# Placement of the softmax-denominator inverse and the division by it in the attention pipeline of a hand-synchronised transformer layer

A Trainium2 kernel in raw Bass, reviewed for correctness before it was run.

## The reference

~~~python
import numpy as np
import jax
import jax.numpy as jnp
def _softmax(x, axis=-1):
    return jax.nn.softmax(x, axis=axis)
def _gelu(x):
    return jax.nn.gelu(x, approximate=True)
def _silu(x):
    return jax.nn.silu(x)
def _sigmoid(x):
    return jax.nn.sigmoid(x)
def _layernorm(x, axis=-1, eps=1e-05):
    m = jnp.mean(x, axis=axis, keepdims=True)
    v = jnp.var(x, axis=axis, keepdims=True)
    return (x - m) / jnp.sqrt(v + eps)
def _scatter_add(tgt, idx, src, axis=0):
    return tgt.at[idx].add(src)
def _segment_sum(src, seg, n):
    return jax.ops.segment_sum(src, seg, n)
kernel_name = 'mk_cond_seq_d1_seqx_r8_cb1afa'
def setup_inputs(seed: int=0):
    np.random.seed(seed)
    _w = jnp.asarray
    def _rec_inputs():
        import jax
        import jax.numpy as jnp
        _rk = jax.random.key(seed)
        x = -0.0002928 + 1 * jax.random.normal(jax.random.fold_in(_rk, 1), (8, 256, 128), jnp.float32)
        _lenS = 256 - jax.random.randint(jax.random.fold_in(_rk, 7), (8,), 0, max(1, 256 // 4) + 1, jnp.int32)
        _lenS2 = 256 - jax.random.randint(jax.random.fold_in(_rk, 8), (8,), 0, max(1, 256 // 4) + 1, jnp.int32)
        cond_1024 = 0.000887014 + 1.03683 * jax.random.normal(jax.random.fold_in(_rk, 11), (8, 128), jnp.float32)
        _validS = jnp.arange(256)[None, :] < _lenS[:, None]
        _validS2 = jnp.arange(256)[None, :] < _lenS2[:, None]
        _causal = jnp.tril(jnp.ones((256, 256), dtype=bool))
        mask_BxS_ik0 = jnp.where(jnp.broadcast_to(_validS[:, :], (8, 256)), 0, 1).astype(jnp.int32)
        return (x, cond_1024, mask_BxS_ik0)
    x, cond_1024, mask_BxS_ik0 = _rec_inputs()
    def _L0_cond_setup():
        import jax, jax.numpy as jnp
        import numpy as np
        EMBED = 128
        HEADS = 16
        HEAD_DIM = EMBED // HEADS
        MLP = 4 * EMBED
        EPS = 1e-06
        def _adaln(x, c, norm_w, scale_w, scale_b, shift_w, shift_b):
            sc = jax.nn.silu(c)
            shift = sc @ shift_w.T + shift_b
            scale = jnp.clip(sc @ scale_w.T + scale_b + 1.0, 0.1, 10.0)
            norm = jnp.maximum(jnp.linalg.norm(x, axis=-1, keepdims=True) * x.shape[-1] ** (-0.5), EPS)
            h = x / norm * norm_w
            return h * scale[:, None, :] + shift[:, None, :]
        def _attention(x, attention_mask, qkv_w, proj_w, proj_b):
            B, N, C = x.shape
            qkv = (x @ qkv_w.T).reshape(B, N, 3, HEADS, HEAD_DIM)
            q = qkv[:, :, 0].transpose(0, 2, 1, 3)
            k = qkv[:, :, 1].transpose(0, 2, 1, 3)
            v = qkv[:, :, 2].transpose(0, 2, 1, 3)
            attn = jnp.einsum('bhnd,bhmd->bhnm', q, k) * HEAD_DIM ** (-0.5)
            mask = attention_mask[:, None, None, :]
            attn = jnp.where(mask == 0, -jnp.inf, attn)
            all_inf = jnp.all(attn == -jnp.inf, axis=-1, keepdims=True)
            attn = jnp.where(all_inf, 0.0, attn)
            p = jax.nn.softmax(attn, axis=-1)
            out = jnp.einsum('bhnm,bhmd->bhnd', p, v).transpose(0, 2, 1, 3).reshape(B, N, C)
            return out @ proj_w.T + proj_b
        def _mlp(x, w1, b1, w2, b2):
            h = x @ w1.T + b1
            x1, x2 = jnp.split(h, 2, axis=-1)
            return jax.nn.silu(x1) * x2 @ w2.T + b2
        key = jax.random.key(seed)
        ks = jax.random.split(key, 16)
        B, N, C = (2, 256, EMBED)
        x = jax.random.normal(ks[0], (B, N, C), dtype=jnp.float32)
        c = jax.random.normal(ks[1], (B, C), dtype=jnp.float32)
        attention_mask = jax.random.randint(ks[2], (B, N), 0, 2, dtype=jnp.int32)
        s = 0.02
        params = {'norm_w': jnp.ones((C,), jnp.float32), 'scale_w': s * jax.random.normal(ks[3], (C, C), jnp.float32), 'scale_b': s * jax.random.normal(ks[4], (C,), jnp.float32), 'shift_w': s * jax.random.normal(ks[5], (C, C), jnp.float32), 'shift_b': s * jax.random.normal(ks[6], (C,), jnp.float32), 'qkv_w': s * jax.random.normal(ks[7], (3 * C, C), jnp.float32), 'proj_w': s * jax.random.normal(ks[8], (C, C), jnp.float32), 'proj_b': s * jax.random.normal(ks[9], (C,), jnp.float32), 'mlp_w1': s * jax.random.normal(ks[10], (2 * MLP, C), jnp.float32), 'mlp_b1': s * jax.random.normal(ks[11], (2 * MLP,), jnp.float32), 'mlp_w2': s * jax.random.normal(ks[12], (C, MLP), jnp.float32), 'mlp_b2': s * jax.random.normal(ks[13], (C,), jnp.float32)}
        return {'x': x, 'c': c, 'attention_mask': attention_mask, **params}
    _L0_cond_all = _L0_cond_setup()
    _L0_cond_in = {k: v for k, v in _L0_cond_all.items() if k in ('norm_w', 'scale_w', 'scale_b', 'shift_w', 'shift_b', 'qkv_w', 'proj_w', 'proj_b', 'mlp_w1', 'mlp_b1', 'mlp_w2', 'mlp_b2')}
    del _L0_cond_all
    return {'x': x, 'cond_1024': cond_1024, 'mask_BxS_ik0': mask_BxS_ik0, 'L0_cond_norm_w': _L0_cond_in['norm_w'], 'L0_cond_scale_w': _L0_cond_in['scale_w'], 'L0_cond_scale_b': _L0_cond_in['scale_b'], 'L0_cond_shift_w': _L0_cond_in['shift_w'], 'L0_cond_shift_b': _L0_cond_in['shift_b'], 'L0_cond_qkv_w': _L0_cond_in['qkv_w'], 'L0_cond_proj_w': _L0_cond_in['proj_w'], 'L0_cond_proj_b': _L0_cond_in['proj_b'], 'L0_cond_mlp_w1': _L0_cond_in['mlp_w1'], 'L0_cond_mlp_b1': _L0_cond_in['mlp_b1'], 'L0_cond_mlp_w2': _L0_cond_in['mlp_w2'], 'L0_cond_mlp_b2': _L0_cond_in['mlp_b2']}
def reference(x, cond_1024, mask_BxS_ik0, L0_cond_norm_w, L0_cond_scale_w, L0_cond_scale_b, L0_cond_shift_w, L0_cond_shift_b, L0_cond_qkv_w, L0_cond_proj_w, L0_cond_proj_b, L0_cond_mlp_w1, L0_cond_mlp_b1, L0_cond_mlp_w2, L0_cond_mlp_b2):
    import jax
    import jax.numpy as jnp
    def _L0_cond_ref(x, c, attention_mask, norm_w, scale_w, scale_b, shift_w, shift_b, qkv_w, proj_w, proj_b, mlp_w1, mlp_b1, mlp_w2, mlp_b2):
        import jax, jax.numpy as jnp
        import numpy as np
        EMBED = 128
        HEADS = 16
        HEAD_DIM = EMBED // HEADS
        MLP = 4 * EMBED
        EPS = 1e-06
        def _adaln(x, c, norm_w, scale_w, scale_b, shift_w, shift_b):
            sc = jax.nn.silu(c)
            shift = sc @ shift_w.T + shift_b
            scale = jnp.clip(sc @ scale_w.T + scale_b + 1.0, 0.1, 10.0)
            norm = jnp.maximum(jnp.linalg.norm(x, axis=-1, keepdims=True) * x.shape[-1] ** (-0.5), EPS)
            h = x / norm * norm_w
            return h * scale[:, None, :] + shift[:, None, :]
        def _attention(x, attention_mask, qkv_w, proj_w, proj_b):
            B, N, C = x.shape
            qkv = (x @ qkv_w.T).reshape(B, N, 3, HEADS, HEAD_DIM)
            q = qkv[:, :, 0].transpose(0, 2, 1, 3)
            k = qkv[:, :, 1].transpose(0, 2, 1, 3)
            v = qkv[:, :, 2].transpose(0, 2, 1, 3)
            attn = jnp.einsum('bhnd,bhmd->bhnm', q, k) * HEAD_DIM ** (-0.5)
            mask = attention_mask[:, None, None, :]
            attn = jnp.where(mask == 0, -jnp.inf, attn)
            all_inf = jnp.all(attn == -jnp.inf, axis=-1, keepdims=True)
            attn = jnp.where(all_inf, 0.0, attn)
            p = jax.nn.softmax(attn, axis=-1)
            out = jnp.einsum('bhnm,bhmd->bhnd', p, v).transpose(0, 2, 1, 3).reshape(B, N, C)
            return out @ proj_w.T + proj_b
        def _mlp(x, w1, b1, w2, b2):
            h = x @ w1.T + b1
            x1, x2 = jnp.split(h, 2, axis=-1)
            return jax.nn.silu(x1) * x2 @ w2.T + b2
        x = x + _attention(_adaln(x, c, norm_w, scale_w, scale_b, shift_w, shift_b), attention_mask, qkv_w, proj_w, proj_b)
        x = x + _mlp(_adaln(x, c, norm_w, scale_w, scale_b, shift_w, shift_b), mlp_w1, mlp_b1, mlp_w2, mlp_b2)
        return x
    x = _L0_cond_ref(x, cond_1024, mask_BxS_ik0, L0_cond_norm_w, L0_cond_scale_w, L0_cond_scale_b, L0_cond_shift_w, L0_cond_shift_b, L0_cond_qkv_w, L0_cond_proj_w, L0_cond_proj_b, L0_cond_mlp_w1, L0_cond_mlp_b1, L0_cond_mlp_w2, L0_cond_mlp_b2)
    return x
_drawn_inputs = setup_inputs
def setup_inputs(seed=0):
    import zlib
    import numpy as np
    out = dict(_drawn_inputs(seed))
    spreads = {'L0_cond_norm_w': (1.0, 0.6)}
    factors = {'cond_1024': 7.546,
     'L0_cond_scale_w': 8.0,
     'L0_cond_scale_b': 8.0,
     'L0_cond_shift_w': 7.469,
     'L0_cond_shift_b': 8.0,
     'L0_cond_qkv_w': 4.901,
     'L0_cond_proj_w': 4.794,
     'L0_cond_mlp_w1': 4.266,
     'L0_cond_mlp_b1': 25.884,
     'L0_cond_mlp_w2': 4.269,
     'L0_cond_mlp_b2': 176.32,
     'L0_cond_proj_b': 39.035}
    for name, (base, spread) in spreads.items():
        noise = np.random.default_rng([zlib.crc32(name.encode()), seed]).standard_normal(out[name].shape)
        drawn = base * np.exp(spread * noise) if base else spread * noise
        out[name] = jnp.asarray(drawn.astype(out[name].dtype))
    for name, factor in factors.items():
        out[name] = (out[name] * factor).astype(out[name].dtype)
    return out
~~~

## The kernel before

This version deadlocked:

~~~text
DeadlockException: Deadlock detected!
simulate(): machine quiescent with 6 timeline(s) still parked — deadlock:
  core 0 I-1831: parked on SemWait { wait: SyncWait { sync_type: semaphore, id: 143, ant_name: Some("s_b"), wait_mode: sem_ge_imm, wait_value: Some(25), wait_reg: None }, receive_overhead_ns: 4 }
  core 0 I-197: parked on SemWait { wait: SyncWait { sync_type: semaphore, id: 146, ant_name: Some("s_od"), wait_mode: sem_ge_imm, wait_value: Some(6), wait_reg: None }, receive_overhead_ns: 0 }
  core 0 I-2356: parked on SemWait { wait: SyncWait { sync_type: semaphore, id: 118, ant_name: Some("s_rec"), wait_mode: sem_ge_imm, wait_value: Some(2), wait_reg: None }, receive_overhead_ns: 7 }
  core 0 I-2358: parked on DeviceAcquire { device: Engine { engine: DVE, component: WAIT_STAGE }, role: OTHER, parts: DeviceParts { mask: 65535, mode: 0 } }
  core 0 I-346: parked on SemWait { wait: SyncWait { sync_type: semaphore, id: 139, ant_name: Some("s_ad"), wait_mode: sem_ge_imm, wait_value: Some(74), wait_reg: None }, receive_overhead_ns: 8 }
  core 0 I-926: parked on SemWait { wait: SyncWait { sync_type: semaphore, id: 139, ant_name: Some("s_ad"), wait_mode: sem_ge_imm, wait_value: Some(72), wait_reg: None }, receive_overhead_ns: 12 }
  Core 0: ACT waits for PE, PE waits for DVE, DVE waits for ACT.
[cut]
~~~

~~~python
from contextlib import ExitStack
import concourse.bass as bass
from concourse import mybir
F32 = mybir.dt.float32
BF16 = mybir.dt.bfloat16
I32 = mybir.dt.int32
U32 = mybir.dt.uint32
ALU = mybir.AluOpType
ACT = mybir.ActivationFunctionType
AX = mybir.AxisListType
C = 128
B, N = 8, 256
TOK = B * N
H, D = 16, 8
MLP = 4 * C
G = H // 2
CH = 512
NC = TOK // CH
BC = CH // N
KT = N // 128
VW = D + 1
EPS = 1e-6
MASKED = -float(2 ** 100)
ONES_BF16 = 0x3F803F80
RUNS = [(0, 3), (3 * D, 2), (5 * D, 1)]
ROW_MASK = 6 * D
ROW_MAX = ROW_MASK + 1
HALVES = 2 * B
UNITS = B * G
MT = MLP // C
LATE = 4
V_NORM, V_SCALE_B, V_SHIFT_B, V_PROJ_B, V_B2, V_B1 = 0, 1, 2, 3, 4, 5
NVEC = V_B1 + 2 * MLP // C
def unit_item(u):
    return 2 * u + (max(u, 1) - 1) // 4
def turn_item(k):
    return min(2 * (4 * k + 5), 2 * UNITS) + k
def build(nc, x_t, c_t, mask, vecs, scale_wt, shift_wt, qkv_wt, proj_wt, w1_t, w2_t, out_t):
    q_parts = nc.dram_tensor("q_parts", [H, 3, D, TOK], BF16).ap()
    k_parts = nc.dram_tensor("k_parts", [H, 3, D, TOK], BF16).ap()
    o_rows = nc.dram_tensor("o_rows", [B, H, 32, N], F32).ap()
    ctx = ExitStack()
    with ctx:
        def sb(name, shape, dt=F32):
            return ctx.enter_context(nc.sbuf_tensor(name, shape, dt))
        def sem(name):
            return ctx.enter_context(nc.semaphore(name))
        x_sb = sb("x_sb", [C, TOK])
        c_sb = sb("c_sb", [C, B])
        vec = sb("vec", [C, NVEC])
        mask_sb = sb("mask_sb", [B, N], I32)
        scale_w = sb("scale_w", [C, C])
        shift_w = sb("shift_w", [C, C])
        qkv_w = sb("qkv_w", [C, 3 * C])
        proj_w = sb("proj_w", [C, C])
        w1 = sb("w1", [C, 2 * MLP])
        w2 = sb("w2", [C, MT, C])
        mean_w = sb("mean_w", [C, C])
        ones = sb("ones", [B, C])
        ident = sb("ident", [C, C], BF16)
        eye8 = sb("eye8", [B, B])
        ones_row = sb("ones_row", [1, CH], BF16)
        sig = sb("sig", [C, B])
        cond = sb("cond", [C, B])
        gain = sb("gain", [C, B])
        shift = sb("shift", [C, B])
        half_b1 = sb("half_b1", [C, MT])
        valid = sb("valid", [B, N])
        any_valid = sb("any_valid", [B, 1])
        any_diag = sb("any_diag", [B, B])
        mask_add = sb("mask_add", [B, N], BF16)
        any_all = sb("any_all", [C, B])
        sq = sb("sq", [C, 2, CH])
        rs = sb("rs", [C, NC, CH])
        xn = sb("xn", [C, 2, CH])
        h = sb("h", [C, 2, CH])
        o_den = sb("o_den", [C, NC, CH])
        rest = sb("rest", [C, 2, 2, CH])
        parts = sb("parts", [C, 2, 2, 3, CH], BF16)
        v_all = sb("v_all", [C, B, KT, H, VW])
        k_stack = sb("k_stack", [C, NC, G, CH], BF16)
        q_stack = [sb(f"q_stack{p}", [C, NC, G, CH], BF16) for p in range(2)]
        neg_max = sb("neg_max", [C, 2, KT, 2, G // 2])
        max_parts = sb("max_parts", [C, 2, KT, 2, 2, G // 2], BF16)
        max_rows = sb("max_rows", [2 * G, 2, N], BF16)
        p_exp = sb("p_exp", [C, 4, 2, KT, N])
        o_sb = sb("o_sb", [C, 2, CH])
        o_num = sb("o_num", [C, NC, CH])
        y = rest.rearrange("p c i t -> p (c i) t")
        sq2, rs2 = sq, parts.rearrange("p c i j t -> p (c i j t)").bitcast(F32)[:, 0:NC * CH].rearrange("p (c t) -> p c t", c=NC)
        free = k_stack[:, 0:NC - 1, :, :].rearrange("p c g t -> p (c g t)").bitcast(F32)\
                                         .rearrange("p (s t) -> p s t", t=CH)
        xn2 = h2 = free[:, 0:NC, :]
        x1_half, th, gated, silu = free[:, 4:6, :], free[:, 6:8, :], free[:, 8:11, :], xn
        out_sb = o_num
        bank = ctx.enter_context(nc.psum_tensor("bank", [C, 8, CH], F32))
        s_in = sem("s_in")
        s_x = [sem(f"s_x{c}") for c in range(NC)]
        s_wa = sem("s_wa")
        s_wb = sem("s_wb")
        s_const = sem("s_const")
        s_fill = sem("s_fill")
        s_sig = sem("s_sig")
        s_cond = sem("s_cond")
        s_small = sem("s_small")
        s_tab = sem("s_tab")
        s_sq = sem("s_sq")
        s_ss = sem("s_ss")
        s_rs = sem("s_rs")
        s_inv = sem("s_inv")
        s_inv2 = sem("s_inv2")
        s_rec = sem("s_rec")
        s_xn = sem("s_xn")
        s_mid = sem("s_mid")
        s_h = sem("s_h")
        s_qk = sem("s_qk")
        s_v = sem("s_v")
        s_part0 = [sem("s_part0_q"), sem("s_part0_k")]
        s_rest = [sem("s_rest_q"), sem("s_rest_k")]
        s_v_out = sem("s_v_out")
        s_split = [sem("s_split_q"), sem("s_split_k")]
        s_pw = [sem(f"s_pw{i}") for i in range(2)]
        s_stack = [sem(f"s_stack{c}") for c in range(NC)]
        s_zero = sem("s_zero")
        s_a = sem("s_a")
        s_ad = sem("s_ad")
        s_mp = sem("s_mp")
        s_mr = [sem(f"s_mr{i}") for i in range(2)]
        s_b = sem("s_b")
        s_e = sem("s_e")
        s_pv = sem("s_pv")
        s_od = sem("s_od")
        s_ow = [sem(f"s_ow{i}") for i in range(2)]
        s_or = [sem(f"s_or{c}") for c in range(NC)]
        s_on = sem("s_on")
        s_proj = sem("s_proj")
        s_y = sem("s_y")
        s_sq2 = sem("s_sq2")
        s_ss2 = sem("s_ss2")
        s_rs2 = sem("s_rs2")
        s_xn2 = sem("s_xn2")
        s_h2 = sem("s_h2")
        s_w1 = sem("s_w1")
        s_th = sem("s_th")
        s_silu = sem("s_silu")
        s_gated = sem("s_gated")
        s_w2 = sem("s_w2")
        s_out = sem("s_out")
        s_store = sem("s_store")
        block = ctx.enter_context(nc.Block())
        def stack_row(par, r):
            return 64 * par + r
        @block.sync
        def _(sp):
            sp.dma_start(x_sb[:, 0:CH], x_t[:, 0:CH]).then_inc(s_x[0], 16)
            sp.dma_start(c_sb[:, :], c_t).then_inc(s_in, 16)
            sp.dma_start(vec[:, :], vecs).then_inc(s_in, 16)
            sp.dma_start(mask_sb[:, :], mask).then_inc(s_in, 16)
            sp.dma_start(x_sb[:, CH:2 * CH], x_t[:, CH:2 * CH]).then_inc(s_x[1], 16)
            sp.dma_start(scale_w[:, :], scale_wt).then_inc(s_wa, 16)
            sp.dma_start(shift_w[:, :], shift_wt).then_inc(s_wa, 16)
            sp.dma_start(qkv_w[:, :], qkv_wt).then_inc(s_wa, 16)
            for c in range(2, NC):
                sp.dma_start(x_sb[:, c * CH:(c + 1) * CH], x_t[:, c * CH:(c + 1) * CH]).then_inc(s_x[c], 16)
            sp.dma_start(proj_w[:, :], proj_wt).then_inc(s_wb, 16)
            sp.dma_start(w1[:, :], w1_t).then_inc(s_wb, 16)
            sp.dma_start(w2[:, :, :], w2_t).then_inc(s_wb, 16)
            for c in range(NC):
                for i, scratch in enumerate((q_parts, k_parts)):
                    sp.wait_ge(s_split[i], 2 * (c + 1))
                    for j in range(3):
                        sp.dma_start(scratch[:, j, :, c * CH:(c + 1) * CH],
                                     parts[:, c % 2, i, j, :]).then_inc(s_pw[c % 2], 16)
                sp.wait_ge(s_pw[c % 2], 96 * (c // 2 + 1))
                if c == 0:
                    sp.wait_ge(s_tab, 6)
                sp.wait_ge(s_fill, 3 * (c + 1))
                for par in range(2):
                    for first, n in RUNS:
                        for stack, scratch, j in ((k_stack, k_parts, 3 - n), (q_stack[par], q_parts, 0)):
                            rows = scratch.rearrange("(g r) j d t -> r (j d) g t", r=2)
                            sp.dma_start(stack[stack_row(par, first):stack_row(par, first + n * D), c, :, :],
                                         rows[par, j * D:(j + n) * D, :, c * CH:(c + 1) * CH]).then_inc(s_stack[c], 16)
                    r = stack_row(par, ROW_MASK)
                    for i in range(BC):
                        b = BC * c + i
                        sp.dma_start(k_stack[r:r + 1, c, :, i * N:(i + 1) * N],
                                     mask_add[b:b + 1, :].unsqueeze(1).to_broadcast([1, G, N])).then_inc(s_stack[c], 16)
                    sp.dma_start(q_stack[par][r:r + 1, c, :, :],
                                 ones_row[:, :].unsqueeze(1).to_broadcast([1, G, CH])).then_inc(s_stack[c], 16)
            for k in range(HALVES):
                b, half = divmod(k, 2)
                sp.wait_ge(s_od, k + 1)
                dst = o_rows[b, 8 * half:8 * half + 8, :, :].rearrange("(q j) r t -> (j r) q t", j=4)
                sp.dma_start(dst, o_sb[:, k % 2, :].rearrange("r (q t) -> r q t", q=2)).then_inc(s_ow[k % 2], 16)
                if half:
                    for i in range(2):
                        sp.wait_ge(s_ow[i], 16 * (b + 1))
                    c, at = divmod(b, BC)
                    sp.dma_start(o_num[:, c, at * N:(at + 1) * N], o_rows[b, :, 0:D, :]).then_inc(s_or[c], 16)
                    sp.dma_start(o_den[:, c, at * N:(at + 1) * N],
                                 o_rows[b, :, D:D + 1, :].to_broadcast([H, D, N])).then_inc(s_or[c], 16)
            for c in range(NC):
                sp.wait_ge(s_out, c + 1)
                sp.dma_start(out_t[:, c * CH:(c + 1) * CH], out_sb[:, c, :]).then_inc(s_store, 16)
            sp.wait_ge(s_store, 16 * NC)
        @block.gpsimd
        def _(pool):
            nc.gpsimd.memset(mean_w[:, :], 1.0 / C).then_inc(s_const, 1)
            nc.gpsimd.memset(ident[:, :], 0.0).then_inc(s_const, 1)
            nc.gpsimd.memset(eye8[:, :], 0.0).then_inc(s_const, 1)
            pool.wait_ge(s_const, 3)
            nc.gpsimd.affine_select(out=eye8[:, :], in_=eye8[:, :], compare_op=ALU.not_equal, fill=1.0, base=0,
                                    pattern=[[-1, B]], channel_multiplier=1).then_inc(s_const, 1)
            nc.gpsimd.affine_select(out=ident[:, :], in_=ident[:, :], compare_op=ALU.not_equal, fill=1.0, base=0,
                                    pattern=[[-1, C]], channel_multiplier=1).then_inc(s_const, 1)
            nc.gpsimd.memset(ones[:, :], 1.0).then_inc(s_const, 1)
            nc.gpsimd.memset(ones_row[:, :], 1.0).then_inc(s_const, 1)
            nc.gpsimd.memset(v_all[:, :, :, :, D:VW], 1.0).then_inc(s_const, 1)
            def fill(c):
                for stack, word in ((k_stack, ONES_BF16), (q_stack[0], 0), (q_stack[1], 0)):
                    nc.gpsimd.memset(stack[:, c, :, :].rearrange("p g t -> p (g t)").bitcast(U32), word)\
                      .then_inc(s_fill, 1)
            def last_part(c):
                pool.wait_ge(s_mid, c + 1)
                nc.gpsimd.tensor_tensor(parts[:, c % 2, 1, 0, :], rest[:, c % 2, 1, :], parts[:, c % 2, 1, 1, :],
                                        ALU.subtract).then_inc(s_split[1], 2)
            fill(0)
            for c in range(NC):
                last_part(c)
                if c + 1 < NC:
                    fill(c + 1)
            for k in range(HALVES):
                pool.wait_ge(s_ad, unit_item(4 * k + 3) + 2)
                if k >= 2:
                    pool.wait_ge(s_a, turn_item(k - 2) + 1)
                neg = neg_max[:, k % 2, :, :, :]
                nc.gpsimd.tensor_copy(max_parts[:, k % 2, :, :, 0, :], neg).then_inc(s_mp, 1)
                pool.wait_ge(s_mp, 2 * k + 1)
                nc.gpsimd.tensor_tensor(max_parts[:, k % 2, :, :, 1, :], neg, max_parts[:, k % 2, :, :, 0, :],
                                        ALU.subtract).then_inc(s_mp, 1)
                pool.wait_ge(s_ad, turn_item(k) + 1)
                c, at = divmod(k // 2, BC)
                for par in range(2):
                    r = stack_row(par, ROW_MAX)
                    pool.dma_start(q_stack[par][r:r + 2, c, 4 * (k % 2):4 * (k % 2) + 4, at * N:(at + 1) * N],
                                   max_rows[8 * par:8 * par + 8, k % 2, :]).then_inc(s_mr[k % 2], 16)
        @block.tensor
        def _(pe):
            pe.wait_ge(s_wa, 48)
            pe.wait_ge(s_cond, 2)
            nc.tensor.matmul(bank[:, 0, 0:B], scale_w[:, :], cond[:, :], start=True, stop=True)
            nc.tensor.matmul(bank[:, 1, 0:B], shift_w[:, :], cond[:, :], start=True, stop=True).then_inc(s_small, 1)
            pe.wait_ge(s_const, 6)
            pe.wait_ge(s_tab, 5)
            nc.tensor.matmul(bank[:, 2, 0:B], ones[:, :], any_diag[:, :], start=True, stop=True).then_inc(s_small, 1)
            def mean_square(c):
                pe.wait_ge(s_sq, c + 1)
                if c >= 2:
                    pe.wait_ge(s_rs, c - 1)
                nc.tensor.matmul(bank[:, 3 + c % 2, :], mean_w[:, :], sq[:, c % 2, :],
                                 start=True, stop=True).then_inc(s_ss, 1)
            def qkv(c):
                pe.wait_ge(s_h, BC * (c + 1))
                for i in range(2):
                    if c >= 1:
                        pe.wait_ge(s_rest[i], (BC, 1)[i] * c)
                    nc.tensor.matmul(bank[:, 5 + i, :], qkv_w[:, i * C:(i + 1) * C], h[:, c % 2, :],
                                     start=True, stop=True).then_inc(s_qk, 1)
                if c >= 1:
                    pe.wait_ge(s_v_out, c)
                for t in range(CH // C):
                    mm = nc.tensor.matmul(bank[:, 7, t * C:(t + 1) * C], h[:, c % 2, t * C:(t + 1) * C],
                                          qkv_w[:, 2 * C:3 * C], start=True, stop=True)
                mm.then_inc(s_v, 1)
            def query_scores(u):
                b, g = divmod(u, G)
                c, at = b // BC, (b % BC) * N
                if u % (BC * G) == 0:
                    pe.wait_ge(s_stack[c], 16 * 18)
                for par in range(2):
                    n = unit_item(u) + par
                    if n >= 2:
                        pe.wait_ge(s_ad, n - 1)
                    for t in range(KT):
                        mm = nc.tensor.matmul(bank[:, n % 2, t * N:(t + 1) * N],
                                              q_stack[par][:, c, g, at + t * 128:at + (t + 1) * 128],
                                              k_stack[:, c, g, at:at + N],
                                              start=True, stop=True)
                    mm.then_inc(s_a, 1)
            def turn_maxima(k):
                n = turn_item(k)
                pe.wait_ge(s_ad, n - 1)
                pe.wait_ge(s_mp, 2 * (k + 1))
                for t in range(KT):
                    mm = nc.tensor.transpose(bank[0:2 * G, n % 2, t * 64:(t + 1) * 64].bitcast(BF16),
                                             max_parts[:, k % 2, t, :, :, :].rearrange("p r j g -> p (r j g)"),
                                             ident[:, :])
                mm.then_inc(s_a, 1)
            def key_scores(u):
                b, g = divmod(u, G)
                c, at = b // BC, (b % BC) * N
                if g % 4 == 0:
                    k = u // 4
                    pe.wait_ge(s_mr[k % 2], 32 * (k // 2 + 1))
                if u >= 2:
                    pe.wait_ge(s_e, u - 1)
                for t in range(KT):
                    for par in range(2):
                        mm = nc.tensor.matmul(bank[:, 2 + 2 * (u % 2) + par, t * N:(t + 1) * N],
                                              k_stack[:, c, g, at + t * 128:at + (t + 1) * 128],
                                              q_stack[par][:, c, g, at:at + N],
                                              start=True, stop=True)
                mm.then_inc(s_b, 1)
            def p_times_v(q):
                b, g = divmod(2 * q, G)
                k = q // 2
                pe.wait_ge(s_e, 2 * q + 2)
                if q == 0:
                    pe.wait_ge(s_zero, 1)
                if q % 2 == 0 and k >= 2:
                    pe.wait_ge(s_od, k - 1)
                for t in range(KT):
                    for j in range(4):
                        mm = nc.tensor.matmul(bank[32 * j:32 * j + VW, 6 + k % 2, (q % 2) * N:(q % 2 + 1) * N],
                                              v_all[:, b, t, 2 * g + j, :],
                                              p_exp[:, (2 * q + j // 2) % 4, j % 2, t, :],
                                              start=(t == 0), stop=(t == KT - 1), tile_position=(0, 32 * j))
                mm.then_inc(s_pv, 1)
            def project(c):
                pe.wait_ge(s_on, c + 1)
                if c == 0:
                    pe.wait_ge(s_wb, 48)
                if c == 2:
                    pe.wait_ge(s_y, 1)
                if c == 3:
                    pe.wait_ge(s_rs2, 2)
                nc.tensor.matmul(bank[:, c % 2 if c < 3 else 0, :], proj_w[:, :], o_num[:, c, :],
                                 start=True, stop=True).then_inc(s_proj, 1)
            def mean_square_2(c):
                pe.wait_ge(s_sq2, c + 1)
                if c < 2:
                    pe.wait_ge(s_y, c + 2)
                else:
                    pe.wait_ge(s_rs2, 2 * c - 3)
                nc.tensor.matmul(bank[:, (c + 1) % 2 if c < 3 else 1, :], mean_w[:, :], sq2[:, c % 2, :],
                                 start=True, stop=True).then_inc(s_ss2, 1)
            def mlp_in(n):
                c, m = divmod(n, MT)
                if m == 0:
                    pe.wait_ge(s_h2, BC * (c + 1))
                if n < 2:
                    pe.wait_ge(s_e, UNITS)
                else:
                    pe.wait_ge(s_gated, n - 1)
                for i in range(2):
                    nc.tensor.matmul(bank[:, 2 + 2 * (n % 2) + i, :], w1[:, i * MLP + m * C:i * MLP + (m + 1) * C],
                                     h2[:, c, :], start=True, stop=True).then_inc(s_w1, 1)
            def mlp_out(n):
                c, m = divmod(n, MT)
                pe.wait_ge(s_gated, n + 1)
                if n == 0:
                    pe.wait_ge(s_od, HALVES)
                if m == 0 and c >= 2:
                    pe.wait_ge(s_out, c - 1)
                mm = nc.tensor.matmul(bank[:, 6 + c % 2, :], w2[:, m, :], gated[:, n % 3, :],
                                      start=(m == 0), stop=(m == MT - 1))
                if m == MT - 1:
                    mm.then_inc(s_w2, 1)
            mean_square(0)
            mean_square(1)
            mean_square(2)
            qkv(0)
            mean_square(3)
            qkv(1)
            qkv(2)
            for u in range(4):
                query_scores(u)
            qkv(3)
            for u in range(4, G):
                query_scores(u)
                if u == 4:
                    turn_maxima(0)
            pe.wait_ge(s_const, 8)
            pe.wait_ge(s_v_out, NC)
            for u in range(UNITS):
                if u + G < UNITS:
                    query_scores(u + G)
                if u % 4 == 0 and u < UNITS - 4:
                    turn_maxima(u // 4 + 1)
                key_scores(u)
                if u % 2 == 0 and u >= 2:
                    p_times_v(u // 2 - 1)
                if UNITS - G <= u < UNITS - G + 3:
                    project(u - (UNITS - G))
                if UNITS - G + 3 <= u < UNITS - G + 6:
                    mean_square_2(u - (UNITS - G) - 3)
            p_times_v(UNITS // 2 - 1)
            for n in range(NC * MT):
                mlp_in(n)
                if n >= 1:
                    mlp_out(n - 1)
                if n == LATE:
                    project(NC - 1)
                if n == LATE + 2:
                    mean_square_2(NC - 1)
            mlp_out(NC * MT - 1)
        @block.scalar
        def _(act):
            nc.scalar.preload_act_table_set("natural_log_exp_and_others")
            act.wait_ge(s_in, 48)
            nc.scalar.activation(sig[:, :], c_sb[:, :], ACT.Exp, scale=-1.0).then_inc(s_sig, 1)
            def square(c):
                act.wait_ge(s_x[c], 16)
                if c >= 2:
                    act.wait_ge(s_ss, c - 1)
                nc.scalar.activation(sq[:, c % 2, :], x_sb[:, c * CH:(c + 1) * CH], ACT.Square).then_inc(s_sq, 1)
            def power(t, exponent, s, n):
                nc.scalar.activation(t, t, ACT.Ln).then_inc(s, 1)
                act.wait_ge(s, n)
                nc.scalar.activation(t, t, ACT.Exp, scale=exponent).then_inc(s, 1)
            def inverse_norm(c):
                act.wait_ge(s_rs, c + 1)
                power(rs[:, c, :], -0.5, s_inv, 2 * c + 1)
            def shifted(c):
                for b in range(BC * c, BC * c + BC):
                    at = (b % BC) * N
                    act.wait_ge(s_xn, b + 1)
                    if c >= 2:
                        act.wait_ge(s_v, c - 1)
                    nc.scalar.activation(h[:, c % 2, at:at + N], xn[:, c % 2, at:at + N], ACT.Identity,
                                         bias=shift[:, b:b + 1]).then_inc(s_h, 1)
            def first_parts(c):
                if c >= 2:
                    act.wait_ge(s_pw[c % 2], 96 * (c // 2))
                act.wait_ge(s_qk, 2 * c + 1)
                for i in range(BC):
                    nc.scalar.activation(parts[:, c % 2, 0, 0, i * N:(i + 1) * N], bank[:, 5, i * N:(i + 1) * N],
                                         ACT.Copy, scale=any_all[:, BC * c + i:BC * c + i + 1]).then_inc(s_part0[0], 1)
                act.wait_ge(s_qk, 2 * c + 2)
                nc.scalar.activation(parts[:, c % 2, 1, 2, :], bank[:, 6, :], ACT.Copy).then_inc(s_part0[1], 1)
            def values(c):
                act.wait_ge(s_v, c + 1)
                nc.scalar.activation(v_all[:, BC * c:BC * (c + 1), :, :, 0:D],
                                     bank[:, 7, :].rearrange("p (b t h d) -> p b t h d", b=BC, t=KT, h=H),
                                     ACT.Copy).then_inc(s_v_out, 1)
            square(0)
            square(1)
            inverse_norm(0)
            square(2)
            act.wait_ge(s_tab, 9)
            shifted(0)
            inverse_norm(1)
            square(3)
            shifted(1)
            first_parts(0)
            values(0)
            inverse_norm(2)
            shifted(2)
            first_parts(1)
            values(1)
            inverse_norm(3)
            shifted(3)
            for c in range(2, NC):
                first_parts(c)
                values(c)
            def drain_output(k):
                act.wait_ge(s_pv, 2 * k + 2)
                if k >= 2:
                    act.wait_ge(s_ow[k % 2], 16 * (k // 2))
                nc.scalar.activation(o_sb[:, k % 2, :], bank[:, 6 + k % 2, :], ACT.Copy).then_inc(s_od, 1)
            def inverse_sum(c):
                act.wait_ge(s_or[c], 32 * BC)
                power(o_den[:, c, :], -1.0, s_rec, 2 * c + 1)
            def square_2(c):
                act.wait_ge(s_y, c + 1)
                if c >= 2:
                    act.wait_ge(s_ss2, c - 1)
                nc.scalar.activation(sq2[:, c % 2, :], y[:, c, :], ACT.Square).then_inc(s_sq2, 1)
            def inverse_norm_2(c):
                act.wait_ge(s_rs2, c + 1)
                power(rs2[:, c, :], -0.5, s_inv2, 2 * c + 1)
            def shifted_2(c):
                for b in range(BC * c, BC * c + BC):
                    at = (b % BC) * N
                    act.wait_ge(s_xn2, b + 1)
                    nc.scalar.activation(h2[:, c, at:at + N], xn2[:, c, at:at + N], ACT.Identity,
                                         bias=shift[:, b:b + 1]).then_inc(s_h2, 1)
            for u in range(UNITS):
                act.wait_ge(s_b, u + 1)
                if u >= 4:
                    act.wait_ge(s_pv, u // 2 - 1)
                nc.scalar.activation(p_exp[:, u % 4, :, :, :],
                                     bank[:, 2 + 2 * (u % 2):4 + 2 * (u % 2), :].rearrange("p r (t q) -> p r t q", t=KT),
                                     ACT.Exp, scale=D ** -0.5).then_inc(s_e, 1)
                if u % 4 == 1 and u >= 5:
                    drain_output(u // 4 - 1)
                if u % 16 == 12 and u >= 16:
                    inverse_sum(u // 16 - 1)
                if UNITS - 5 <= u < UNITS - 2:
                    square_2(u - (UNITS - 5))
                if u == UNITS - 1:
                    inverse_norm_2(0)
            drain_output(HALVES - 1)
            shifted_2(0)
            for c in range(1, NC - 1):
                inverse_norm_2(c)
                shifted_2(c)
            for n in range(NC * MT):
                m = n % MT
                act.wait_ge(s_w1, 2 * n + 1)
                if n >= 2:
                    act.wait_ge(s_silu, n - 1)
                nc.scalar.activation(x1_half[:, n % 2, :], bank[:, 2 + 2 * (n % 2), :], ACT.Identity,
                                     bias=half_b1[:, m:m + 1], scale=0.5).then_inc(s_th, 1)
                nc.scalar.activation(th[:, n % 2, :], bank[:, 2 + 2 * (n % 2), :], ACT.Tanh,
                                     bias=half_b1[:, m:m + 1], scale=0.5).then_inc(s_th, 1)
                if n == LATE - 1:
                    inverse_sum(NC - 1)
                if n == LATE + 1:
                    square_2(NC - 1)
                if n == LATE + 3:
                    inverse_norm_2(NC - 1)
                if n == LATE + 4:
                    shifted_2(NC - 1)
        @block.vector
        def _(dve):
            dve.wait_ge(s_in, 48)
            nc.vector.tensor_scalar(half_b1[:, :], vec[:, V_B1:V_B1 + MT], 0.5, None, ALU.mult).then_inc(s_tab, 1)
            nc.vector.tensor_scalar(valid[:, :], mask_sb[:, :], 0.0, None, ALU.not_equal).then_inc(s_tab, 1)
            dve.wait_ge(s_sig, 1)
            nc.vector.tensor_scalar(sig[:, :], sig[:, :], 1.0, None, ALU.add).then_inc(s_tab, 1)
            dve.wait_ge(s_tab, 3)
            nc.vector.tensor_reduce(out=any_valid[:, :], in_=valid[:, :], axis=AX.X, op=ALU.max).then_inc(s_tab, 1)
            dve.wait_ge(s_tab, 4)
            nc.vector.reciprocal(sig[:, :], sig[:, :]).then_inc(s_cond, 1)
            dve.wait_ge(s_cond, 1)
            nc.vector.tensor_tensor(cond[:, :], c_sb[:, :], sig[:, :], ALU.mult).then_inc(s_cond, 1)
            dve.wait_ge(s_const, 5)
            nc.vector.tensor_scalar(any_diag[:, :], eye8[:, :], any_valid[:, :], None, ALU.mult).then_inc(s_tab, 1)
            nc.vector.tensor_scalar(valid[:, :], valid[:, :], 1.0, -MASKED, ALU.subtract, ALU.mult).then_inc(s_cond, 1)
            dve.wait_ge(s_cond, 3)
            nc.vector.tensor_scalar(mask_add[:, :], valid[:, :], any_valid[:, :], None, ALU.mult).then_inc(s_tab, 1)
            dve.wait_ge(s_small, 2)
            nc.vector.tensor_copy(any_all[:, :], bank[:, 2, 0:B]).then_inc(s_tab, 1)
            nc.vector.tensor_scalar(shift[:, :], bank[:, 1, 0:B], vec[:, V_SHIFT_B:V_SHIFT_B + 1], None,
                                    ALU.add).then_inc(s_tab, 1)
            nc.vector.tensor_scalar(gain[:, :], bank[:, 0, 0:B], vec[:, V_SCALE_B:V_SCALE_B + 1], 1.0,
                                    ALU.add, ALU.add).then_inc(s_tab, 1)
            dve.wait_ge(s_tab, 9)
            nc.vector.tensor_scalar(gain[:, :], gain[:, :], 0.1, 10.0, ALU.max, ALU.min).then_inc(s_tab, 1)
            dve.wait_ge(s_tab, 10)
            nc.vector.tensor_scalar(gain[:, :], gain[:, :], vec[:, V_NORM:V_NORM + 1], None, ALU.mult).then_inc(s_tab, 1)
            dve.wait_ge(s_tab, 11)
            def guard(c):
                dve.wait_ge(s_ss, c + 1)
                nc.vector.tensor_scalar(rs[:, c, :], bank[:, 3 + c % 2, :], EPS * EPS, None,
                                        ALU.max).then_inc(s_rs, 1)
            def norm(c):
                dve.wait_ge(s_inv, 2 * c + 2)
                for i in range(BC):
                    b = BC * c + i
                    if c >= 2:
                        dve.wait_ge(s_h, b - 3)
                    nc.vector.scalar_tensor_tensor(out=xn[:, c % 2, i * N:(i + 1) * N],
                                                   in0=x_sb[:, b * N:(b + 1) * N], scalar=gain[:, b:b + 1],
                                                   in1=rs[:, c, i * N:(i + 1) * N],
                                                   op0=ALU.mult, op1=ALU.mult).then_inc(s_xn, 1)
            def split(c):
                q_part, k_part, rest_q, rest_k = parts[:, c % 2, 0, :, :], parts[:, c % 2, 1, :, :], *(
                    rest[:, c % 2, i, :] for i in range(2))
                if c >= 2:
                    dve.wait_ge(s_split[1], 2 * (c - 1))
                dve.wait_ge(s_part0[0], BC * (c + 1))
                for i in range(BC):
                    at = slice(i * N, (i + 1) * N)
                    nc.vector.scalar_tensor_tensor(out=rest_q[:, at], in0=bank[:, 5, at],
                                                   scalar=any_all[:, BC * c + i:BC * c + i + 1], in1=q_part[:, 0, at],
                                                   op0=ALU.mult, op1=ALU.subtract).then_inc(s_rest[0], 1)
                dve.wait_ge(s_part0[1], c + 1)
                nc.vector.tensor_tensor(rest_k, bank[:, 6, :], k_part[:, 2, :], ALU.subtract).then_inc(s_rest[1], 1)
                dve.wait_ge(s_rest[0], BC * (c + 1))
                nc.vector.tensor_copy(q_part[:, 1, :], rest_q).then_inc(s_split[0], 1)
                dve.wait_ge(s_rest[1], c + 1)
                nc.vector.tensor_copy(k_part[:, 1, :], rest_k).then_inc(s_mid, 1)
                dve.wait_ge(s_split[0], 2 * c + 1)
                nc.vector.tensor_tensor(q_part[:, 2, :], rest_q, q_part[:, 1, :], ALU.subtract).then_inc(s_split[0], 1)
            def maxima(u):
                k, g = divmod(u, 4)
                if g == 0 and k >= 2:
                    dve.wait_ge(s_mp, 2 * (k - 1))
                for par in range(2):
                    n = unit_item(u) + par
                    dve.wait_ge(s_a, n + 1)
                    nc.vector.tensor_reduce(out=neg_max[:, k % 2, :, par, g],
                                            in_=bank[:, n % 2, :].rearrange("p (t k) -> p t k", t=KT),
                                            axis=AX.X, op=ALU.max, negate=True).then_inc(s_ad, 1)
            def turned(k):
                n = turn_item(k)
                dve.wait_ge(s_a, n + 1)
                if k >= 2:
                    dve.wait_ge(s_mr[k % 2], 32 * (k // 2))
                nc.vector.tensor_copy(max_rows[:, k % 2, :],
                                      bank[0:2 * G, n % 2, 0:2 * 64].bitcast(BF16)).then_inc(s_ad, 1)
            def over_sum(c):
                dve.wait_ge(s_rec, 2 * c + 2)
                nc.vector.tensor_tensor(o_num[:, c, :], o_num[:, c, :], o_den[:, c, :], ALU.mult).then_inc(s_on, 1)
            def residual(c):
                dve.wait_ge(s_proj, c + 1)
                nc.vector.scalar_tensor_tensor(out=y[:, c, :], in0=bank[:, c % 2 if c < 3 else 0, :],
                                               scalar=vec[:, V_PROJ_B:V_PROJ_B + 1],
                                               in1=x_sb[:, c * CH:(c + 1) * CH], op0=ALU.add, op1=ALU.add).then_inc(s_y, 1)
            def guard_2(c):
                dve.wait_ge(s_ss2, c + 1)
                nc.vector.tensor_scalar(rs2[:, c, :], bank[:, (c + 1) % 2 if c < 3 else 1, :], EPS * EPS, None,
                                        ALU.max).then_inc(s_rs2, 1)
            def norm_2(c):
                dve.wait_ge(s_inv2, 2 * c + 2)
                for i in range(BC):
                    b = BC * c + i
                    nc.vector.scalar_tensor_tensor(out=xn2[:, c, i * N:(i + 1) * N],
                                                   in0=y[:, c, i * N:(i + 1) * N], scalar=gain[:, b:b + 1],
                                                   in1=rs2[:, c, i * N:(i + 1) * N],
                                                   op0=ALU.mult, op1=ALU.mult).then_inc(s_xn2, 1)
            def add_out(c):
                dve.wait_ge(s_w2, c + 1)
                nc.vector.scalar_tensor_tensor(out=out_sb[:, c, :], in0=bank[:, 6 + c % 2, :],
                                               scalar=vec[:, V_B2:V_B2 + 1], in1=y[:, c, :],
                                               op0=ALU.add, op1=ALU.add).then_inc(s_out, 1)
            guard(0)
            guard(1)
            norm(0)
            guard(2)
            norm(1)
            split(0)
            guard(3)
            norm(2)
            split(1)
            norm(3)
            split(2)
            for u in range(4):
                maxima(u)
            split(3)
            dve.wait_ge(s_v_out, NC)
            nc.vector.memset(bank[:, 6:8, :], 0.0).then_inc(s_zero, 1)
            for u in range(4, UNITS):
                maxima(u)
                if u % 4 == 0:
                    turned(u // 4 - 1)
                if u % 16 == 15 and u >= 31:
                    over_sum(u // 16 - 1)
            turned(HALVES - 1)
            for c in range(3):
                residual(c)
            for c in range(3):
                guard_2(c)
            for c in range(3):
                norm_2(c)
            for n in range(NC * MT):
                c, m = divmod(n, MT)
                dve.wait_ge(s_th, 2 * n + 2)
                nc.vector.scalar_tensor_tensor(out=silu[:, n % 2, :], in0=th[:, n % 2, :], scalar=1.0,
                                               in1=x1_half[:, n % 2, :], op0=ALU.add, op1=ALU.mult).then_inc(s_silu, 1)
                dve.wait_ge(s_silu, n + 1)
                dve.wait_ge(s_w1, 2 * n + 2)
                b1 = vec[:, V_B1 + MT + m:V_B1 + MT + m + 1]
                nc.vector.scalar_tensor_tensor(out=gated[:, n % 3, :], in0=bank[:, 3 + 2 * (n % 2), :], scalar=b1,
                                               in1=silu[:, n % 2, :], op0=ALU.add, op1=ALU.mult).then_inc(s_gated, 1)
                if n == LATE - 1:
                    over_sum(NC - 1)
                if n == LATE:
                    residual(NC - 1)
                if n == LATE + 2:
                    guard_2(NC - 1)
                if n == LATE + 3:
                    norm_2(NC - 1)
                if m == 0 and c >= 1:
                    add_out(c - 1)
            add_out(NC - 1)
def kernel(x, cond_1024, mask_BxS_ik0, L0_cond_norm_w, L0_cond_scale_w, L0_cond_scale_b, L0_cond_shift_w,
           L0_cond_shift_b, L0_cond_qkv_w, L0_cond_proj_w, L0_cond_proj_b, L0_cond_mlp_w1, L0_cond_mlp_b1,
           L0_cond_mlp_w2, L0_cond_mlp_b2):
    import numpy as np
    import concourse.bacc as bacc
    from concourse.bass_utils import run_bass_kernel_spmd
    def turned(a):
        return np.ascontiguousarray(np.asarray(a).T)
    vectors = [np.asarray(v).reshape(-1, C) for v in
               (L0_cond_norm_w, L0_cond_scale_b, L0_cond_shift_b, L0_cond_proj_b, L0_cond_mlp_b2, L0_cond_mlp_b1)]
    w2 = np.asarray(L0_cond_mlp_w2).T.reshape(MT, C, C).transpose(1, 0, 2)
    arrays = {
        "x_t": turned(np.asarray(x).reshape(TOK, C)),
        "c_t": turned(cond_1024),
        "mask": np.ascontiguousarray(mask_BxS_ik0),
        "vecs": turned(np.concatenate(vectors, axis=0)),
        "scale_wt": turned(L0_cond_scale_w),
        "shift_wt": turned(L0_cond_shift_w),
        "qkv_wt": turned(L0_cond_qkv_w),
        "proj_wt": turned(L0_cond_proj_w),
        "w1_t": turned(L0_cond_mlp_w1),
        "w2_t": np.ascontiguousarray(w2),
    }
    nc = bacc.Bacc("TRN2", target_bir_lowering=False, num_devices=1)
    args = [nc.dram_tensor(name, a.shape, mybir.dt.from_np(a.dtype), kind="ExternalInput").ap()
            for name, a in arrays.items()]
    out_t = nc.dram_tensor("out_t", (C, TOK), F32, kind="ExternalOutput").ap()
    build(nc, *args, out_t)
    result = run_bass_kernel_spmd(nc, [arrays], core_ids=[0]).results[0]["out_t"]
    return np.ascontiguousarray(result.T).reshape(B, N, C)
~~~

## The change

The kernel computes one conditioned transformer layer in raw Bass, with query scores running eight units ahead of key scores so that row maxima are ready in time. This version moves `inverse_sum(c)` on ScalarE to unit 16(c+1)+7. It moves `over_sum(c)` on VectorE to unit 16(c+2)+1 for the first two chunks and after the last `turned` for the third. VectorE then asks for each reciprocal only when ScalarE is able to have produced it, and the projection and second norm of the first three chunks still overlap the last eight units.

~~~diff
--- before.py
+++ after.py
@@ -494,9 +494,9 @@
                                      bank[:, 2 + 2 * (u % 2):4 + 2 * (u % 2), :].rearrange("p r (t q) -> p r t q", t=KT),
                                      ACT.Exp, scale=D ** -0.5).then_inc(s_e, 1)
                 if u % 4 == 1 and u >= 5:
                     drain_output(u // 4 - 1)
-                if u % 16 == 12 and u >= 16:
+                if u % 16 == 7 and u >= 16:
                     inverse_sum(u // 16 - 1)
                 if UNITS - 5 <= u < UNITS - 2:
                     square_2(u - (UNITS - 5))
                 if u == UNITS - 1:
@@ -646,11 +646,12 @@
             for u in range(4, UNITS):
                 maxima(u)
                 if u % 4 == 0:
                     turned(u // 4 - 1)
-                if u % 16 == 15 and u >= 31:
-                    over_sum(u // 16 - 1)
+                if u % 16 == 1 and u >= 33:
+                    over_sum(u // 16 - 2)
             turned(HALVES - 1)
+            over_sum(2)
             for c in range(3):
                 residual(c)
             for c in range(3):
                 guard_2(c)
~~~

## The check

The check is the build for the chip, then a run in the instruction-level simulator with its race detector on. The run must end, and the outputs must be finite and agree with the reference within bounds. The ways it can end:

A. it passes
B. a data race: two accesses to the same memory (SBUF, PSUM or DRAM) that nothing orders, a PSUM bank conflict among them
C. a semaphore race: a wait that different increments can meet, or an increment or clear that is not ordered with a wait and can change what the wait sees
D. deadlock or hang: instructions wait on each other for ever, whether the build finds the cycle, the simulator stops, or the run times out
E. NaN or inf turns up in an output or on the way
F. wrong values: finite, but they differ from the reference by more than the check allows
G. a read of memory that was never written or still holds another tile's data, or an access out of bounds
H. the build refuses the kernel: no space, an operand or instruction that the hardware rules do not allow, or a check of the builder such as low-precision accumulation
I. the chip stops the program with an error

## The review, before the run

**The old cycle.** VectorE's `maxima(u)` runs eight units ahead of ScalarE's exp. The old `over_sum(0)` after `maxima(31)` needed ScalarE at unit 28, while the tensor engine needed VectorE to go on.

Now `over_sum(0)` follows `maxima(33)`. That unit's scores are issued in PE trip 25, after `key_scores(24)`, so ScalarE can finish unit 23.
- `inverse_sum(0)` at unit 23 needs `s_or[0]` = 64. That needs drains 0 to 3, the last at unit 17, and it needs `s_pv` 8 from `p_times_v(7)` in trip 16.
- Chunk 1: `drain_output(7)` at 33, inverse at 39, division at 49.
- Chunk 2: `drain_output(11)` at 49, inverse at 55, division after `turned(15)`.
- `project(2)` in trip 58 waits for `s_on` 3. `turned(15)` needs `turn_maxima(15)` from trip 56 and turn 13's DMAs, which need only earlier work, so no cycle remains.

**Later waits.**
- `mean_square_2(0)` in trip 59 needs `square_2(0)`, which follows exp 59. `key_scores(59)` is already issued.
- The late chunk resolves in order: inverse at n=3, project at 4, square at 5, mean at 6, inverse norm at 7, shift at 8. Its `s_h2` 8 is needed at n=12.

**Semaphore counts.**
- `s_stack` gets 18 DMAs per chunk and `s_or` four. `s_ow` and `s_mr` are waited for before their slot is used again.
- `s_rec` and `s_inv2` reach 2c+2 in order.

**Reused SBUF.**
- `rs2` over `parts`, `y` over `rest`, and the MLP tiles over `k_stack` chunks 0 to 2 are all written after PE-chained waits.
- `gated` has three slots. `s_w1` for `mlp_in(n)` implies that `mlp_out(n-3)` has finished.
- `o_num` becomes `out_sb` only after `project(c)`.

**PSUM banks 2 to 7.** `s_e`, `s_gated`, `s_od` and `s_out` each cover the previous reader.

**PSUM banks 0 and 1 at the handover to projection.** This is the place that deserves the least trust.
- The last score item is `unit_item(63)` + 1 = 142, in bank 0.
- The last turn is `turn_item(15)` = 128 + 15 = 143, in bank 1.
- `project(0)` writes bank 0. `turn_maxima(15)` waited for `s_mp` 32, and Pool had waited for `s_ad` 143 first, so the read of item 142 is ordered.
- `project(1)` writes all of bank 1 in trip 57. Its only own wait is `pe.wait_ge(s_on, c + 1)`, that is 2, which `over_sum(1)` gives after `maxima(49)`.
- VectorE reads bank 1 in `turned(15)`, from `bank[0:2 * G, n % 2, 0:2 * 64]`, after that increment. The read is announced by `s_ad` 144.

No PE wait between `turn_maxima(15)` and `project(1)` carries `s_ad` 144:
- `key_scores(56)` waits for `s_mr[0]` 256, which is turn 14, and for `s_e` 55.
- `p_times_v(27)` waits for `s_e` 56, and `key_scores(57)` for the same.
- `project(0)` adds `s_on` 1 and `s_wb` 48.
- ScalarE's exps up to 55 depend on PE and the output DMAs, not on late VectorE work.
- The wait that would cover it, `s_mr[1]` for k=15, comes only in `key_scores(60)`.

So a PE write and a VectorE read of the same bank and partitions are unordered. The usual timing probably has the read finish first, but nothing enforces it. The Trainium skill's PSUM page says the hardware neither arbitrates nor stalls such an overlap. `project(2)` is safe through `s_y` 1 and `s_on` 3. `mean_square_2` and `project(3)` are safe through `s_y` and `s_rs2`.

The earlier version deadlocked near unit 31 and never executed this handover, so its run says nothing about it.

**Numerics.** The tanh form of silu, the mask term multiplied by `any_valid`, and the positive sums under Ln all look right. The 23 padding rows per quadrant in banks 6 and 7 are zeroed before they are drained.

Chances: A 0.14, B 0.73, C 0.03, D 0.04, E 0.01, F 0.03, G 0.01, H 0.01, I 0.00.

Forecast: B

## The result

The version failed with a data race.

~~~text
PsumBankConflict: PSUM bank conflict (core 0): PE WRITE(bank) and the earlier DVE READ(bank) both use PSUM bank 1, partitions 0-31, and nothing orders them: the earlier instruction is DVE instruction #197 and engine PE is only synchronized with DVE instructions through #196. Two engines may not access one 2048-byte PSUM bank within the same 32-partition quadrant at the same time, reads included and whether or not their bytes overlap (here partitions 0-15 on DVE and 0-127 on PE): the bank is one single-ported RAM per partition and the hardware does not arbitrate. On trn2 the NEFF runs to completion and NRT reports TRAINIUM_NC_ERROR_TYPE_PSUM_COLLISION (NRT_EXEC_COMPLETED_WITH_ERR, code 1004), a colliding read can return corrupted data and a colliding Activation or DVE write is mostly dropped; measured for every pairing of a PE write, an Activation read or write and a DVE read or write in one block, clean across quadrants and across banks. Order the two with a semaphore wait, or put them on different banks. (neuron-cc's scheduler fences such pairs, in a pass concourse does not run; Tile serializes the accesses to each PSUM bank.)
Prior Instruction I-2521 : DVE TensorCopy wait:S[s_mr1]>=224 out=[dt.bfloat16@max_rows_set+256:[[512, 16], [1, 256]]] in=[dt.bfloat16@bank_set+1024:[[8192, 16], [1, 256]]]  update:S[s_ad]++1
Current Instruction I-1492 :  PE Matmult wait:S[s_on]>=2 out=[dt.float32@bank_set+512:[[4096, 128], [1, 512]]] in=[dt.float32@o_num_set+512:[[2048, 128], [1, 512]], dt.float32@proj_w_set:[[128, 128], [1, 128]]] start_tensor_calc=True stop_tensor_calc=True tile_size=(128, 128) tile_position=(0, 0)  update:S[s_proj]++1
~~~

## The repair

A later version passed the same check. Against the failing version:

~~~diff
--- before.py
+++ after.py
@@ -331,6 +331,7 @@
                 pe.wait_ge(s_on, c + 1)
                 if c == 0:
                     pe.wait_ge(s_wb, 48)
+                    pe.wait_ge(s_ad, turn_item(HALVES - 1) + 1)
                 if c == 2:
                     pe.wait_ge(s_y, 1)
                 if c == 3:
~~~

## Why

**The two instructions.** The matmul in the message waits for `s_on` at 2, writes `bank_set+512` (fp32, so bank 1) and increments `s_proj`. That is `project(1)`, which writes `bank[:, c % 2 if c < 3 else 0, :]`.

The copy waits for `s_mr1` at 224, writes `max_rows_set+256` and increments `s_ad`. In `turned(k)` the wait is `32 * (k // 2)` = 224, so `k // 2` is 7, and the odd half of `max_rows` makes k = 15. It reads bank `n % 2` with `turn_item(15)` = 128 + 15 = 143, which is bank 1.

The count agrees. Leaving waits out, VectorE issues these before `turned(15)`:
- 14 preamble operations, 4 guards, 8 norm operations and 24 split operations
- 128 maxima reductions and one memset
- 15 earlier `turned` copies and two `over_sum`

That is 196, so `turned(15)` is #197 and the last reduction of `maxima(63)` is #196.

**What the tensor engine knows.** In trip 56 it issues `turn_maxima(15)`, `key_scores(56)`, `p_times_v(27)` and `project(0)`. Trip 57 issues `key_scores(57)` and `project(1)`.

`turn_maxima(15)` waits for `s_mp` 32. Pool made that increment after waiting for `unit_item(63) + 2` = 143 on `s_ad`. So PE is ordered after the 143rd increment, made by #196. The read by `turned(15)` is announced by increment 144.

None of the later waits carries 144. `key_scores(56)` takes `s_mr[0]` 256 (turn 14) and `s_e` 55. `p_times_v(27)` and `key_scores(57)` take `s_e` 56. `project(0)` takes `s_on` 1 and `s_wb` 48.

`project(1)` itself takes `s_on` 2, which `over_sum(1)` makes after `maxima(49)`, long before `turned(15)`. The matmul also fills bank 1 after PE's own transposes for turn 15, and nothing makes it wait until VectorE has taken them out. The first PE wait that covers this read is `s_on` 3 in `project(2)`, in trip 58 and so after the write: `over_sum(2)` follows `turned(15)` on VectorE.

**Where it came from.** The change did not write the missing wait. `project` is outside the diff, and with the old placement `over_sum(1)` came after `maxima(47)`, also before `turned(15)`. The earlier version stopped at `over_sum(0)` and never reached this handover. Removing that deadlock exposed the race.

**The repair.** The added line is `pe.wait_ge(s_ad, turn_item(HALVES - 1) + 1)` under `if c == 0:`, that is `s_ad` at 144. Only VectorE increments `s_ad`, by one and in its own order, so 144 means `turned(15)` has completed. The wait sits before `project(0)`, and `project(1)` follows on the same engine.

This is a real order, not a silenced check. It closes no cycle: `turned(15)` needs `turn_maxima(15)`, which is earlier on PE, and turn 13's DMAs, which need only earlier work. The repaired version passed.

`project(0)` did not need the wait for its own bank 0. Putting the same wait under `c == 1` should also suffice, not run. The repair touches neither `inverse_sum` nor `over_sum`.

**Not settled.** The message reports a missing order. It does not show that the two accesses overlapped in time, or what value would have been copied had the write come first.

## On a chip

It could do harm on a chip if the matmul and the copy overlap in time, or if the write comes first. By the Trainium skill's PSUM page, the hardware does not arbitrate between two engines on one bank and 32-partition quadrant: it raises a collision error and a colliding read can return wrong data, which here would be the row maxima of the last half. Whether they would overlap in practice is not shown.

## The review in hindsight

The forecast and the cause were both right, down to the two instructions. The deciding step was to list every wait between `turn_maxima(15)` and `project(1)` and ask of each whether it carries the last read: "No PE wait between `turn_maxima(15)` and `project(1)` carries `s_ad` 144". The tool's "only synchronized with DVE instructions through #196" is the same statement, since #196 makes increment 143.

Two further steps helped. The review computed the bank of the last score item and of the last turn separately, so the safe bank 0 did not vouch for bank 1. It also noted that the earlier version "deadlocked near unit 31 and never executed this handover", so it gave the unchanged lines of `project` no credit for having run.

The remark that the read probably finishes first is left open by the run. One detail was wrong: the review said the covering wait comes only in `key_scores(60)`, although `project(2)` in trip 58 already has one in `s_on` 3, as the review's own remark on `project(2)` implies. The forecast does not depend on it, since both come after `project(1)`.

## What to carry to other kernels

When a change removes a deadlock, review the code behind the old stopping point as if it were new, because no run has yet reached it. Where a PSUM bank passes from one phase to another, find its last reader on another engine, compute the semaphore value that announces that read, and check that some wait before the new writer reaches it. A wait on a different semaphore that the same engine incremented earlier does not cover a later read by that engine.
